# A change to a kernel

A Trainium2 kernel in raw Bass. Each change is traced through the code before it is run; then its result is given, and at the end why.

## The inputs

From the reference program:

~~~python
kernel_name = 'mk_xattn_ffn_d2_seqx_r8_94d4c2'
~~~

The reference program's inputs, by name, type and shape:

~~~text
x: float32 [4, 256, 256]
ctx_2048: float32 [4, 256, 256]
mask_BxSxS2_ff0: float32 [4, 256, 256]
L0_ffn_w_gate_up: float32 [2048, 256]
L0_ffn_w_proj: float32 [256, 1024]
L1_xattn_wq: float32 [256, 256]
L1_xattn_bq: float32 [256]
L1_xattn_wk: float32 [256, 256]
L1_xattn_bk: float32 [256]
L1_xattn_wv: float32 [256, 256]
L1_xattn_bv: float32 [256]
L1_xattn_wo: float32 [256, 256]
L1_xattn_bo: float32 [256]
L1_ffn_ln_w: float32 [256]
L1_ffn_ff_ln_w: float32 [256]
L1_ffn_wq: float32 [256, 2048]
L1_ffn_wk: float32 [256, 512]
L1_ffn_wv: float32 [256, 512]
L1_ffn_wo: float32 [2048, 256]
L1_ffn_wg: float32 [256, 16]
L1_ffn_w1: float32 [16, 256, 256]
L1_ffn_w3: float32 [16, 256, 256]
L1_ffn_w2: float32 [16, 256, 256]
~~~

## The kernel

This version passes the check below. Parts that the changes do not touch are left out, as marked.

~~~python
import concourse.bass as bass
from concourse import mybir
from contextlib import ExitStack
F32 = mybir.dt.float32
F16 = mybir.dt.float16
BF16 = mybir.dt.bfloat16
I32 = mybir.dt.int32
U16 = mybir.dt.uint16
ALU = mybir.AluOpType
ACT = mybir.ActivationFunctionType
AX = mybir.AxisListType
P = 128
B, S, D = 4, 256, 256
TOKENS = B * S
T = TOKENS // P
KB = D // P
TB = S // P
CHUNK = 512
# ... lines 19 to 34 left out
SLOT = 32
XG = XH * SLOT // P
XU = XG * TB
NH, NG, HD = 32, 8, 64
GH = NH // NG
AU = NG * TB
QF = NH * HD
OB = QF // P
NE = 16
TOP_K = 4
WS = 64.0
NEG = -1e30
ARENA = 38912
TILES = NE + TOKENS * TOP_K // P
SLOT0 = 14336
EW = 3 * KB * D
HROW = 2 * D + 2 * NE
YROWS = TOKENS * TOP_K + 1 + TILES * P
GROUP_AT = (TOKENS * 2 + 1, TOKENS * 3 + 1, TOKENS, 0)
# ... lines 54 to 59 stand in the diff
        def sb(name, shape, dt):
            return top.enter_context(nc.sbuf_tensor(name, shape, dt))
        def sem(name):
            return top.enter_context(nc.semaphore(name))
        x = sb("x", [P, T, D], F32)
        xn = sb("xn", [P, T, D], F32)
        work = sb("work", [P, T, D], F32)
        work2 = sb("work2", [P, T, D], F32)
        xt_hi = sb("xt_hi", [P, KB, TOKENS], F16)
        xt_lo = sb("xt_lo", [P, KB, TOKENS], F16)
        ct_hi = sb("ct_hi", [P, B, KB, S], F16)
        ct_lo = sb("ct_lo", [P, B, KB, S], F16)
        ident = sb("ident", [P, P], F32)
        ident_bf = sb("ident_bf", [P, P], BF16)
        ident_h = sb("ident_h", [P, P], F16)
        group_ones = sb("group_ones", [P, P], BF16)
        causal = sb("causal", [P, P], BF16)
# ... lines 77 to 110 left out
        def carver(at, end):
            def carve(shape, dt):
                nonlocal at
                size = 1
                for n in shape:
                    size *= n
                words = size * (4 if dt in (F32, I32) else 2) // 4
                assert at + words <= end, (at, words, end)
                v = arena[:, at:at + words]
                at += words
                if dt != F32:
                    v = v.bitcast(dt)
                names = "abcd"[:len(shape)]
                if len(shape) > 1:
                    v = v.rearrange(f"p ({' '.join(names)}) -> p {' '.join(names)}",
                                    **{n: s for n, s in zip(names, shape)})
                return v
            return carve
# ... lines 129 to 161 left out
        wo_hi = carver(14336, 16384)([OB, D], F16)
        wo_lo = carver(9216, 11264)([OB, D], F16)
        ckv = carver(20480, 22528)
        wkv_hi = ckv([2, KB, NG * HD], F16)
        wkv_lo = ckv([2, KB, NG * HD], F16)
# ... lines 167 to 177 left out
        c2 = carver(28672, 37888)
        masked = c2([2, 4, S], F32)
        xp = c2([2, 4, S], F32)
        xpt = c2([2, TB, 4 * P], F32)
        xnm = c2([4, 4], F32)
        mask = carver(35072, 37120)([B, TB, S], F32)
# ... lines 184 to 205 stand in the diff
        slot_ids = route[:, 0:64].bitcast(F16)
        tile_ids = route[:, 64:88].bitcast(F16)
        first_base = route[:, 97:113]
# ... lines 209 to 222 left out
        order = c6([T * NE], F32)
# ... lines 224 to 228 left out
        place = c6([T * NE], F32)
# ... lines 230 to 237 left out
        index = c6([TILES], I32)
# ... lines 239 to 254 left out
        ps = top.enter_context(nc.psum_tensor("ps", [P, 8, 512], F32))[:, :, :]
        ps_h = ps.bitcast(F16)
# ... lines 257 to 338 left out
        proj = sem("proj")
        rope_parts = sem("rope_parts")
        roped = sem("roped")
        tok_hi = sem("tok_hi")
        tok_split = sem("tok_split")
        kb_zeroed = sem("kb_zeroed")
        v_ready = sem("v_ready")
        tok_transposed = sem("tok_transposed")
        qt_act = sem("qt_act")
        qt_vec = sem("qt_vec")
        a_scores = sem("a_scores")
        a_max = sem("a_max")
        a_exp = sem("a_exp")
        a_pt_trans = sem("a_pt_trans")
        a_pt = sem("a_pt")
        a_pt2 = sem("a_pt2")
        a_o = sem("a_o")
        a_rec = sem("a_rec")
        a_o_read = sem("a_o_read")
        a_norm = sem("a_norm")
        ot_hi_ready = sem("ot_hi_ready")
        wo_out = sem("wo_out")
        x4_added = sem("x4_added")
# ... lines 362 to 394 left out
        y_store = nc.dram_tensor("y_store", (YROWS, D), F32, kind="Internal").ap()
# ... lines 396 to 399 left out
        FW_LAG = 2
        def bank_like(bank, dst):
# ... lines 402 to 411 stand in the diff
                return [(st, a["wq"].rearrange("(k p) h -> k p h", p=P)[i])]
            if i == 2:
                halves = st.rearrange("p (w k h) -> p w k h", w=2, k=KB)
                return [(halves[:, j, :, :], a[n].rearrange("(k p) h -> p k h", p=P)) for j, n in enumerate(("wk", "wv"))]
            o = (i - 3) * (OB // 2)
            return [(st.rearrange("p (o d) -> p o d", d=D),
                     a["wo"].rearrange("(o p) d -> p o d", p=P)[:, o:o + OB // 2, :])]
# ... lines 419 to 425 left out
        def stage_wait(eng, i):
            eng.wait_ge(stage_loaded[i % 2], 16 * sum(FW_DMAS[i % 2:i + 1:2]))
        def load_expert(sp, a, e):
            dst = e_raw[e % 2].rearrange("p (k w h) -> p k w h", k=KB, w=3)
            for j, name in enumerate(("w1", "w3", "w2")):
                src = a[name].rearrange("e (k p) h -> e p k h", p=P)[e]
                sp.dma_start(dst[:, :, j, :], src).then_inc(stage_loaded[e % 2], 16)
# ... lines 433 to 437 left out
        def hidden_weights(slot, half, k):
            at = half * EW + k * 3 * D
            return w_exp[:, slot, at:at + 2 * D]
        def down_weights(slot, half, k):
            at = half * EW + k * 3 * D + 2 * D
            return w_exp[:, slot, at:at + D]
        @block.sync
        def _(sp):
# ... lines 446 to 516 left out
        def _(pool):
# ... lines 518 to 570 left out
            def cross_k_lo(b):
                for g in range(XG):
# ... lines 573 to 576 left out
                    nc.gpsimd.tensor_tensor(kl[:, g, :], ky[:, g, :], kh[:, g, :], ALU.subtract).then_inc(xk_ready, 1)
            pool.wait_ge(xw_loaded, 80)
            nc.gpsimd.tensor_scalar(mask, mask, -1.0, 1.0, ALU.mult, ALU.mult).then_inc(mask_negated, 1)
            def cut_expert(e):
                raw, cut = e_raw[e % 2], e_cut[e % 2]
                pool.wait_ge(stage_loaded[e % 2], 16 * sum(FW_DMAS[e % 2::2]) + 48 * (e // 2 + 1))
                if e >= 2:
                    pool.wait_ge(e_kept[e % 2], 16 * (e // 2))
                for dst in (cut[:, 0:EW], raw):
                    parts = dst.rearrange("p (k c) -> p k c", k=KB)
                    src = raw.rearrange("p (k c) -> p k c", k=KB)
# ... lines 588 to 592 left out
                nc.gpsimd.tensor_tensor(cut[:, EW:2 * EW], raw, cut[:, 0:EW], ALU.subtract).then_inc(e_cut_ready, 1)
# ... lines 594 to 609 left out
            link(nc.gpsimd.tensor_tensor(shifted[:, :], shifted[:, :], meanvar[:, :, 1], ALU.mult))
            link(nc.gpsimd.tensor_scalar(shifted[:, :], shifted[:, :], LN_EPS, 0.0, ALU.add, ALU.add))
# ... lines 612 to 642 stand in the diff
                .then_inc(trash_made, 1)
            for c in range(2):
                ts = slice(c * TC, (c + 1) * TC)
                pool.wait_ge(h_hi_made, c + 1)
                nc.gpsimd.tensor_tensor(hrow[:, ts, D:2 * D], work[:, ts, :], hrow[:, ts, 0:D], ALU.subtract)\
# ... lines 648 to 667 left out
        def _(act):
            for i in range(PIECES):
                act.wait_ge(w0_loaded[i], 16)
                nc.scalar.activation(w_abs[:, i, :], w32[:, i, :], ACT.Abs).then_inc(w0_cast, 1)
                nc.scalar.activation(w_bf[:, i, :], w32[:, i, :], ACT.Copy).then_inc(w0_cast, 1)
            def group_means(i):
                act.wait_ge(w0_sums, i + 1)
                nc.scalar.activation(w_sc[:, i // 4, (i % 4) * 512:(i % 4) * 512 + 512], ps[:, 4 + i % 4, :],
                                     ACT.Copy, scale=1.0 / 64).then_inc(w0_scale, 1)
# ... lines 677 to 684 left out
            for k in range(KB):
                act.wait_ge(q_transposed, k + 1)
                nc.scalar.activation(q_t[:, k, :], ps_bf[:, k, :], ACT.Copy).then_inc(qt_ready, 1)
            nc.scalar.activation(ct_hi[:, :, :, :], ctx32, ACT.Copy, scale=WS).then_inc(ct_hi_ready, 1)
            act.wait_ge(fp8_scale_set, 1)
            for t in range(T):
                act.wait_ge(fp8_product, t + 1)
                for m in range(2):
                    nc.scalar.activation(work[:, t, m * P:(m + 1) * P], ps[:, (t % 4) * 2, m * P:(m + 1) * P],
                                         ACT.Copy, scale=fp8_scale[:, t, 0, m:m + 1]).then_inc(fp8_first, 1)
# ... lines 695 to 719 left out
            for i, dst in enumerate((xwq_hi[:, 0, :], xwq_hi[:, 1, :], xwo_hi[:, :, :])):
                act.wait_ge(x8w_transposed, i + 1)
                nc.scalar.activation(dst, bank_like(4 + i, dst), ACT.Copy, scale=WS).then_inc(xw_hi_ready, 1)
            act.wait_ge(const_loaded, CONSTS)
            nc.scalar.activation(wg_hi[:, :, :], wg[:, :, :], ACT.Copy, scale=WS).then_inc(xw_hi_ready, 1)
            split_hi(1, None)
            act.wait_ge(bq4_ready, 1)
            def cross_hi(b, dst, bank, projected, bias, scale, signal):
                for g in range(XG):
                    act.wait_ge(projected, b * XG + g // 2 * 2 + 2)
                    nc.scalar.activation(dst[:, g, :], ps[:, bank + g // 2, (g % 2) * S:(g % 2) * S + S], ACT.Identity,
                                         bias=bias[:, g:g + 1], scale=scale).then_inc(signal, 1)
            def cross_q(b):
                cross_hi(b, qh, 0, xq_proj, bq4, -0.25 / WS, xq_h)
            def cross_k(b):
                cross_hi(b, kh, 2, xk_proj, bk, 1.0 / (WS * WS), xk_h)
                for g in range(2, XG):
                    nc.scalar.activation(ky[:, g, :], ps[:, 3, (g % 2) * S:(g % 2) * S + S], ACT.Identity,
                                         bias=bk[:, g:g + 1], scale=1.0 / (WS * WS)).then_inc(xk_y2, 1)
            def exponentials(b, i):
                n = b * XU + i
                act.wait_ge(x_masked, n + 1)
                if i >= 2 or not isinstance(b, int) or b:
                    act.wait_ge(x_pt_trans, n - 1)
                for h in range(4):
                    nc.scalar.activation(xp[:, i % 2, h, :], masked[:, i % 2, h, :], ACT.Exp,
                                         bias=xnm[:, i % 4, h:h + 1], scale=-1.0).then_inc(x_exp, 1)
            def cross_attend(b, more):
                def pt_second(u):
                    n = b * XU + u
                    act.wait_ge(x_pt_trans, n + 1)
                    if u >= 2:
                        act.wait_ge(x_o, n - 1)
                    nc.scalar.activation(xpt[:, u % 2, 1, :], ps[:, 5, :], ACT.Copy).then_inc(x_pt2, 1)
# ... lines 754 to 773 left out
            exponentials(0, 0)
            exponentials(0, 1)
            with act.Fori(0, B - 1) as b:
                cross_attend(b, True)
# ... lines 778 to 842 stand in the diff
            act.wait_ge(src_ready, 5)
            row_hi(0)
# ... lines 845 to 847 left out
            nc.scalar.activation(expw, expw, ACT.Exp).then_inc(logits_exp, 1)
            def turned_in(i):
# ... lines 850 to 852 left out
                nc.scalar.activation(xg[:, i % 2, :, :].rearrange("p k q -> p (k q)"), ps_h[:, i % 2, 0:2 * KB * P],
                                     ACT.Copy).then_inc(xg_ready, 1)
            def turned_act(i):
# ... lines 856 to 858 left out
                nc.scalar.activation(act_t[:, i % 2, :, :].rearrange("p k q -> p (k q)"), ps_h[:, 4 + i % 2, 0:2 * KB * P],
                                     ACT.Copy).then_inc(act_t_ready, 1)
            turned_in(0)
            for i in range(TILES):
# ... lines 863 to 872 left out
                nc.scalar.activation(act_hi[:, i % 2, :], ps[:, 2 + i % 2, 0:D], ACT.Copy).then_inc(m_act_hi, 1)
            turned_act(TILES - 1)
        @block.vector
        def _(vec):
# ... lines 877 to 882 left out
            def stat(t, src):
                nc.vector.bn_stats(stats[:, t, :], src[:, t, :]).then_inc(stat_made, 1)
# ... lines 885 to 1112 left out
            def cross_attend(b, more):
# ... lines 1114 to 1131 left out
                for t in range(TB):
                    vec.wait_ge(x_turned_back, b * TB + t + 1)
                    o = ps[:, 4 + t, :].rearrange("p (h d) -> p h d", d=SLOT)
                    nc.vector.reciprocal(xrec[:, t, :].unsqueeze(2), o[:, :, XD:XD + 1]).then_inc(x_rec, 1)
# ... lines 1136 to 1152 left out
            for t in range(T):
# ... lines 1154 to 1156 left out
                if t:
                    vec.wait_ge(xo_added, t)
                    stat(t - 1, x)
            vec.wait_ge(xo_added, T)
            stat(T - 1, x)
            vec.wait_ge(e_cut_ready, NE)
            for i in range(2):
                vec.wait_ge(e_kept[i], 16 * NE // 2)
# ... lines 1165 to 1179 stand in the diff
                                        sin[:, t, 0:half].unsqueeze(1).broadcast_to([P, 8, half]), ALU.mult)
# ... lines 1181 to 1251 stand in the diff
            nc.vector.tensor_tensor(x[:, T - TB:T, :], x[:, T - TB:T, :], xn[:, T - TB:T, :], ALU.add)
            split_lo(4, ff_ln_w)
# ... lines 1254 to 1283 left out
            nc.vector.tensor_tensor(hrow[:, :, 2 * D:].bitcast(F32), by_token(expw),
                                    wsum.unsqueeze(2).broadcast_to(tokens), ALU.mult).then_inc(h_rows, 1)
            vec.wait_ge(counted, 1)
            before = ps[:, 5, 0:T * NE]
# ... lines 1288 to 1376 left out
        def _(pe):
# ... lines 1378 to 1470 left out
            def products(dst, pairs):
                n = 0
                for (ah, al), (bh, bl) in pairs:
                    for l, r in ((ah, bh), (ah, bl), (al, bh)):
                        last = mm(dst, l, r, start=(n == 0), stop=(n == 3 * len(pairs) - 1))
                        n += 1
                return last
# ... lines 1478 to 1574 left out
            for t in range(T):
                rows = slice(t * P, (t + 1) * P)
                if t >= 4:
                    pe.wait_ge(xo_added, t - 3)
                products(ps[:, 4 + t % 4, 0:D],
                         [((xt_hi[:, k, rows], xt_lo[:, k, rows]), (xwo_hi[:, k, :], xwo_lo[:, k, :]))
                          for k in range(KB)]).then_inc(xo_out, 1)
            pe.wait_ge(xo_added, T)
# ... lines 1583 to 1698 stand in the diff
            for t in range(T):
                rows = slice(t * P, (t + 1) * P)
                last = products(ps[:, 4, t * NE:(t + 1) * NE],
                                [((xt_hi[:, k, rows], xt_lo[:, k, rows]), (wg_hi[:, k, :], wg_lo[:, k, :]))
# ... lines 1703 to 1804 left out
    half = HD // 2
# ... lines 1806 to 1841 left out
~~~

## The check

Each version is built for the chip and then run in the instruction-level simulator with its race detector on. The run must end, and the outputs must be finite and agree with the reference within bounds. A version can fail by a data race, a semaphore race, a deadlock, NaN or inf, wrong values, a read of memory that it has not written, or a refusal by the build. The simulator fills memory that was never written with NaN and refuses most reads of bytes that still belong to an earlier tile. The race detector takes semaphore waits and drains, with what follows from them, as order. Queue order serves between TensorE's matmuls and transposes, except in the row-tile case below; on another engine it does not order a compute instruction's write after an earlier compute instruction's read, whatever the distance. It also counts as data races, when nothing orders them, two engines on one PSUM bank and 32-partition quadrant, reads included; two matmuls from different row tiles of one tiling mode into one bank and quadrant; and two Pool instructions in which different Q7 cores both read or both write the same 16 partitions, the cores being counted from each operand's start partition. A wait on an engine's compute instruction covers its earlier compute instructions. Most reads of SBUF or PSUM bytes last written under another tensor's name are refused, padding included.

## Change 1, to the kernel above

~~~diff
--- before.py
+++ after.py
@@ -54,6 +54,40 @@
 GBUF = 8
 AHEAD = 7
 YBUF = 4
+UNITS = B * AU
+KEY, VAL = 0, 5
+def in_place_order():
+    first = [(KEY, 0), (KEY, 1), (1, 0), (1, 1), (VAL, 0), (VAL, 1), (2, 0), (2, 1)]
+    order = [(0, c, t, -1) for c, t in first]
+    own = [(3, 0), (3, 1), (4, 0), (4, 1)]
+    following = [(KEY, 0), (KEY, 1), (VAL, 0), (VAL, 1), (1, 0), (1, 1), (2, 0), (2, 1)]
+    at = [0, 1, 2, 4, 5, 6, 8, 9, 10, 12, 13, 14]
+    for b in range(B):
+        groups = [(b, c, t) for c, t in own] + [(b + 1, c, t) for c, t in following if b + 1 < B]
+        order += [g + (b * AU + u,) for g, u in zip(groups, at)]
+    return order
+SIDE = in_place_order()
+SIDE_BANK = [(7, 6, 5, 2, 1, 0, 7, 6)[n] if n < 8 else 7 for n in range(len(SIDE))]
+ROPES = [n for n, g in enumerate(SIDE) if g[1] != VAL]
+VALS = [n for n, g in enumerate(SIDE) if g[1] == VAL]
+QS = [n for n, g in enumerate(SIDE) if g[1] not in (KEY, VAL)]
+QRING = 4
+def turns_in_order():
+    order = [(0, 0, -1, 4, "act"), (0, 1, -1, 3, "vec"), (1, 0, -1, 4, "act"), (1, 1, -1, 3, "vec"),
+             (2, 0, -1, 4, "act"), (3, 0, -1, 3, "vec")]
+    at = {(2, 0): 0, (2, 1): 1, (3, 0): 2, (3, 1): 3, (4, 0): 4, (4, 1): 6, (1, 0): 12, (1, 1): 14}
+    keys = {(0, 0): 7, (0, 1): 8, (1, 0): 9, (1, 1): 10}
+    later = []
+    for n, (b, c, t, _) in enumerate(SIDE):
+        if n < 4 or c == VAL:
+            continue
+        if c == KEY:
+            later += [(n, h, (b - 1) * AU + keys[t, h]) for h in range(2)]
+        else:
+            later.append((n, 0, (b - 1 if c == 1 else b) * AU + at[c, t]))
+    later.sort(key=lambda r: r[2])
+    return order + [(n, h, u, 4, "vec" if u % 2 else "act") for n, h, u in later]
+TURNS = turns_in_order()
 def build(nc, a, out):
     top = ExitStack()
     with top:
@@ -184,22 +218,21 @@
         xrec = c2([TB, XH], F32)
         c3 = carver(0, 9216)
         qt = c3([NH, S], F16)
-        kat = c3([NG, S], F16)
-        ot_hi, ot_lo = ([c3([OB, P], F16) for _ in range(TB)] for _ in range(2))
+        kat = [c3([NG, S], F16) for _ in range(2)]
+        kbt = [c3([NG, S], F16) for _ in range(2)]
+        ot_hi = c3([4, 2, P], F16)
+        ot_lo = c3([4, 2, P], F16)
         c4 = carver(11264, 14336)
-        kbt = c4([NG, S], F16)
-        ap_ = [c4([GH, S], F32), c4([GH, S], F32)]
+        ap_ = [c4([GH, S], F32) for _ in range(3)]
         c5 = carver(28672, 37888)
-        ap_.append(c5([GH, S], F32))
         yb = c5([2, 512], F32)
         yr = c5([2, 512], F32)
-        q2 = [c5([NH, 2, HD], F16),
-              work2[:, :, :].rearrange("p t d -> p (t d)").bitcast(F16).rearrange("p (h m d) -> p h m d", m=2, d=HD)]
+        q2 = c5([QRING, 8, 2, HD], F16)
         apt = c5([2, TB, GH * P], F32)
         ka, kb2 = ([c5([NG, 2, HD], F16), t[:, 0:2, :, :].rearrange("p b k n -> p (b k n)")
                     .rearrange("p (g m d) -> p g m d", m=2, d=HD)] for t in (ct_hi, ct_lo))
         anm, asum, arec = (tiny[:, i * 16:(i + 1) * 16].rearrange("p (u h) -> p u h", u=4) for i in range(3))
-        av = carver(37888, 38912)([TB, NG * HD], F32)
+        av = [carver(37888, 38912)([TB, NG * HD], F32), c5([TB, NG * HD], F32)]
         e_raw = [t[:, 0:EW // D, :].rearrange("p t d -> p (t d)") for t in (xn, work2)]
         e_cut = [carver(11264 + i * EW, 11264 + i * EW + EW)([2 * EW], F16) for i in range(2)]
         w_exp = carver(SLOT0, ARENA)([NE, 2 * EW], F16)
@@ -402,10 +435,39 @@
             if len(dst.shape) == 2:
                 return ps[:, bank, :]
             return ps[:, bank, :].rearrange("p (k d) -> p k d", k=KB)
-        def turn_bank(n):
-            return (6, 7, 0, 1, 2, 3, 4, 5, 6, 7, 2, 3)[n]
         def heads_bank(bank):
             return ps_h[:, bank, :].rearrange("p (h q) -> p h q", q=P)
+        def ropes_to(n):
+            return sum(m <= n for m in ROPES)
+        def vals_to(n):
+            return sum(m <= n for m in VALS)
+        def turn_of(n, half=0):
+            return [(m, h) for m, h, *_ in TURNS].index((n, half))
+        def read_out(r):
+            who = TURNS[r][4]
+            return (qt_act if who == "act" else qt_vec), sum(x[4] == who for x in TURNS[:r + 1])
+        def turn_target(r):
+            n, half = TURNS[r][:2]
+            b, c, t, _ = SIDE[n]
+            rows = slice(t * P, (t + 1) * P)
+            if c == KEY:
+                return (kbt if half else kat)[b % 2][:, :, rows]
+            return qt[:, c * 8 - 8:c * 8, rows]
+        def turns_at(u):
+            return [r for r, x in enumerate(TURNS) if x[2] == u]
+        def sides_at(u):
+            return [n for n, x in enumerate(SIDE) if x[3] == u]
+        def scores_of(u):
+            if u % TB:
+                return ps[:, 1:3, :].rearrange("p m (h l) -> p m h l", l=S)
+            return ps[:, 0:1, :].rearrange("p m (h l) -> p m h l", l=P)
+        def head_scores(u, h):
+            L = (u % TB + 1) * P
+            if u % TB:
+                return ps[:, 1 + h // 2, (h % 2) * S:(h % 2) * S + L]
+            return ps[:, 0, h * P:h * P + L]
+        def half_heads(n):
+            return q2[:, QS.index(n) % QRING, :, :, :]
         def stage_parts(a, i):
             st = stage[:, i % 2, :]
             if i < 2:
@@ -612,31 +674,35 @@
             nc.gpsimd.tensor_tensor(rstd2[:, :], shifted[:, :], half_neg[:, :], ALU.pow).then_inc(rstd_ready, 1)
             for t in range(TB):
                 nc.gpsimd.memset(kb2[t][:, :, 1, :], 0.0).then_inc(kb_zeroed, 1)
-            def token_lo(b):
-                for t in range(TB):
-                    for c in range(5):
-                        n = t * 5 + c
-                        pool.wait_ge(tok_hi, b * 10 + n + 1)
-                        y = yb[:, n % 2, :].rearrange("p (h d) -> p h d", d=HD)
-                        if c:
-                            q = q2[t][:, c * 8 - 8:c * 8, :, :]
-                            nc.gpsimd.tensor_tensor(q[:, :, 1, :], y, q[:, :, 0, :], ALU.subtract).then_inc(tok_split, 1)
-                        else:
-                            nc.gpsimd.tensor_tensor(kb2[t][:, :, 0, :], y, ka[t][:, :, 0, :], ALU.subtract)\
-                                .then_inc(tok_split, 1)
-            def attend(b, more):
-                for u in range(AU):
-                    L = (u % 2 + 1) * P
-                    pool.wait_ge(a_rec, b * AU + u + 1)
-                    p = ap_[u % 3][:, :, 0:L]
-                    nc.gpsimd.tensor_tensor(p, p, arec[:, u % 4, :].unsqueeze(2).broadcast_to([P, GH, L]), ALU.mult)\
-                        .then_inc(a_norm, 1)
-                if more:
-                    token_lo(b + 1)
-            token_lo(0)
-            with pool.Fori(0, B - 1) as b:
-                attend(b, True)
-            attend(B - 1, False)
+            def token_lo(n):
+                b, c, t, _ = SIDE[n]
+                m = ROPES.index(n)
+                pool.wait_ge(tok_hi, m + 1)
+                y = yb[:, m % 2, :].rearrange("p (h d) -> p h d", d=HD)
+                lo, hi = (kb2[t], ka[t]) if c == KEY else (half_heads(n), half_heads(n))
+                nc.gpsimd.tensor_tensor(lo[:, :, 0 if c == KEY else 1, :], y, hi[:, :, 0, :], ALU.subtract)\
+                    .then_inc(tok_split, 1)
+            def rope_sum(n):
+                m = ROPES.index(n)
+                pool.wait_ge(rope_parts, m + 1)
+                nc.gpsimd.tensor_tensor(yb[:, m % 2, :], yb[:, m % 2, :], yr[:, m % 2, :], ALU.add).then_inc(roped, 1)
+            def normalise(u):
+                L = (u % TB + 1) * P
+                pool.wait_ge(a_rec, u + 1)
+                p = ap_[u % 3][:, :, 0:L]
+                nc.gpsimd.tensor_tensor(p, p, arec[:, u % 4, :].unsqueeze(2).broadcast_to([P, GH, L]), ALU.mult)\
+                    .then_inc(a_norm, 1)
+            for n in sides_at(-1):
+                if n in ROPES:
+                    token_lo(n)
+            for i in range(UNITS + 1):
+                before = [n for n in sides_at(i - 1) if n in ROPES] if i else []
+                for n in before:
+                    rope_sum(n)
+                if i:
+                    normalise(i - 1)
+                for n in before:
+                    token_lo(n)
             root_rms(5)
             pool.wait_ge(src_ready, 5)
             nc.gpsimd.iota(trash_ids, pattern=[[P, TILES]], base=2 * TOKENS + 1, channel_multiplier=1)\
@@ -778,65 +844,67 @@
             cross_attend(B - 1, False)
             split_hi(2, None)
             split_hi(3, ln_w)
-            def token_hi(b, n):
-                t, c = n // 6, n % 6
-                if c == 5:
-                    act.wait_ge(proj, b * 12 + n + 1)
-                    nc.scalar.activation(av[:, t, :], ps[:, c, :], ACT.Copy, scale=1.0 / WS).then_inc(v_ready, 1)
+            def token_hi(n):
+                b, c, t, _ = SIDE[n]
+                if c == VAL:
+                    act.wait_ge(proj, n + 1)
+                    nc.scalar.activation(av[b % 2][:, t, :], ps[:, SIDE_BANK[n], :], ACT.Copy, scale=1.0 / WS)\
+                        .then_inc(v_ready, 1)
                     return
-                m = t * 5 + c
-                act.wait_ge(roped, b * 10 + m + 1)
+                m = ROPES.index(n)
                 y = yb[:, m % 2, :].rearrange("p (h d) -> p h d", d=HD)
-                if c:
-                    last = nc.scalar.activation(q2[t][:, c * 8 - 8:c * 8, 0, :], y, ACT.Copy)
+                if c == KEY:
+                    if b:
+                        act.wait_ge(tok_transposed, turn_of(SIDE.index([g for g in SIDE if g[:3] == (b - 1, c, t)][0]), 1) + 1)
+                    act.wait_ge(roped, m + 1)
+                    nc.scalar.activation(ka[t][:, :, :, :], y.unsqueeze(2).broadcast_to([P, NG, 2, HD]), ACT.Copy)\
+                        .then_inc(tok_hi, 1)
                 else:
-                    last = nc.scalar.activation(ka[t][:, :, :, :], y.unsqueeze(2).broadcast_to([P, NG, 2, HD]), ACT.Copy)
-                last.then_inc(tok_hi, 1)
-            def turned_tokens(b):
-                for n in (0, 3, 6, 9):
-                    t, i = n // 6, n % 6
-                    act.wait_ge(tok_transposed, b * 12 + n + 1)
-                    dst = qt[:, i * 8 - 16:i * 8 - 8, t * P:(t + 1) * P] if i else kat[:, :, t * P:(t + 1) * P]
-                    nc.scalar.activation(dst, heads_bank(turn_bank(n)), ACT.Copy).then_inc(qt_act, 1)
-            def attend(b, more):
-                def pt_second(u):
-                    act.wait_ge(a_pt_trans, b * AU + u + 1)
-                    if u >= 2:
-                        act.wait_ge(a_o, b * AU + u - 1)
-                    nc.scalar.activation(apt[:, u % 2, 1, :], ps[:, 5, :], ACT.Copy).then_inc(a_pt2, 1)
-                def output_hi(u):
-                    act.wait_ge(a_o, b * AU + u + 1)
-                    g, t = u // TB, u % TB
-                    nc.scalar.activation(ot_hi[t][:, g * 2:g * 2 + 2, :].rearrange("p o q -> p (o q)"),
-                                         ps[:, 6 + u % 2, 0:2 * P], ACT.Copy).then_inc(ot_hi_ready, 1)
-                for i in range(AU + 5):
-                    if i >= 5:
-                        output_hi(i - 5)
-                    if 3 <= i < AU + 3 and i % 2 == 0:
-                        pt_second(i - 3)
-                    if i < AU:
-                        n = b * AU + i
-                        L = (i % 2 + 1) * P
-                        act.wait_ge(a_max, n + 1)
-                        if i >= 3:
-                            act.wait_ge(a_pt_trans, n - 2)
-                        for h in range(GH):
-                            nc.scalar.activation(ap_[i % 3][:, h, 0:L],
-                                                 ps[:, (i % 2) * 2 + h // 2, (h % 2) * S:(h % 2) * S + L],
-                                                 ACT.Exp, bias=anm[:, i % 4, h:h + 1],
-                                                 accum_out=asum[:, i % 4, h:h + 1]).then_inc(a_exp, 1)
-                    if more and AU + 1 <= i < AU + 3:
-                        token_hi(b + 1, i - AU - 1)
-                if more:
-                    for n in range(2, 12):
-                        token_hi(b + 1, n)
-                    turned_tokens(b + 1)
-            for n in range(12):
-                token_hi(0, n)
-            turned_tokens(0)
-            with act.Fori(0, B - 1) as b:
-                attend(b, True)
-            attend(B - 1, False)
+                    if QS.index(n) >= QRING:
+                        act.wait_ge(tok_transposed, turn_of(QS[QS.index(n) - QRING]) + 1)
+                    act.wait_ge(roped, m + 1)
+                    nc.scalar.activation(half_heads(n)[:, :, 0, :], y, ACT.Copy).then_inc(tok_hi, 1)
+            def turned_tokens(r):
+                act.wait_ge(tok_transposed, r + 1)
+                nc.scalar.activation(turn_target(r), heads_bank(TURNS[r][3]), ACT.Copy).then_inc(qt_act, 1)
+            def pt_second(u):
+                act.wait_ge(a_pt_trans, u + 1)
+                if u >= 2:
+                    act.wait_ge(a_o, u - 1)
+                nc.scalar.activation(apt[:, u % 2, 1, :], ps[:, 4, :], ACT.Copy).then_inc(a_pt2, 1)
+            def output_hi(u):
+                act.wait_ge(a_o, u + 1)
+                if u >= 4:
+                    act.wait_ge(wo_out, u - 3)
+                nc.scalar.activation(ot_hi[:, u % 4, :, :].rearrange("p o q -> p (o q)"), ps[:, 5, 0:2 * P], ACT.Copy)\
+                    .then_inc(ot_hi_ready, 1)
+            def exponentials(u):
+                L = (u % TB + 1) * P
+                act.wait_ge(a_max, u + 1)
+                if u >= 3:
+                    act.wait_ge(a_pt_trans, u - 2)
+                for h in range(GH):
+                    nc.scalar.activation(ap_[u % 3][:, h, 0:L], head_scores(u, h), ACT.Exp, bias=anm[:, u % 4, h:h + 1],
+                                         accum_out=asum[:, u % 4, h:h + 1]).then_inc(a_exp, 1)
+            for n in sides_at(-1)[:6]:
+                token_hi(n)
+            for r in turns_at(-1):
+                if TURNS[r][4] == "act":
+                    turned_tokens(r)
+            for n in sides_at(-1)[6:]:
+                token_hi(n)
+            for i in range(UNITS + 3):
+                if i >= 3:
+                    output_hi(i - 3)
+                if 2 <= i < UNITS + 2 and i % 2:
+                    pt_second(i - 2)
+                for n in sides_at(i - 1) if i else []:
+                    token_hi(n)
+                for r in turns_at(i - 1) if i else []:
+                    if TURNS[r][4] == "act":
+                        turned_tokens(r)
+                if i < UNITS:
+                    exponentials(i)
             def row_hi(c):
                 ts = slice(c * TC, (c + 1) * TC)
                 nc.scalar.activation(hrow[:, ts, 0:D], work[:, ts, :], ACT.Copy).then_inc(h_hi_made, 1)
@@ -1165,15 +1233,15 @@
             layernorm(3)
             rms_scale(4)
             split_lo(3, ln_w)
-            def rope(b, n):
-                t, c = n // 5, n % 5
-                bank = c
-                vec.wait_ge(proj, b * 12 + t * 6 + c + 1)
-                if n >= 2 or not isinstance(b, int):
-                    vec.wait_ge(tok_split, b * 10 + n - 1)
+            def rope(n):
+                b, c, t, _ = SIDE[n]
+                m = ROPES.index(n)
+                vec.wait_ge(proj, n + 1)
+                if m >= 2:
+                    vec.wait_ge(tok_split, m - 1)
                 hv = "p (h d) -> p h d"
-                src = ps[:, bank, :].rearrange(hv, d=HD)
-                y, r = yb[:, n % 2, :].rearrange(hv, d=HD), yr[:, n % 2, :].rearrange(hv, d=HD)
+                src = ps[:, SIDE_BANK[n], :].rearrange(hv, d=HD)
+                y, r = yb[:, m % 2, :].rearrange(hv, d=HD), yr[:, m % 2, :].rearrange(hv, d=HD)
                 half = HD // 2
                 nc.vector.tensor_tensor(y, src, cos[:, t, :].unsqueeze(1).broadcast_to([P, 8, HD]), ALU.mult)
                 nc.vector.tensor_tensor(r[:, :, 0:half], src[:, :, half:HD],
@@ -1181,71 +1249,67 @@
                 nc.vector.tensor_tensor(r[:, :, half:HD], src[:, :, 0:half],
                                         sin[:, t, half:HD].unsqueeze(1).broadcast_to([P, 8, half]), ALU.mult)\
                     .then_inc(rope_parts, 1)
-                vec.wait_ge(rope_parts, b * 10 + n + 1)
-                nc.vector.tensor_tensor(yb[:, n % 2, :], yb[:, n % 2, :], yr[:, n % 2, :], ALU.add).then_inc(roped, 1)
-            def score_max(b, i):
-                n = b * AU + i
-                L = (i % 2 + 1) * P
-                sp_ = (i % 2) * 2
-                vec.wait_ge(a_scores, n + 1)
-                scores = ps[:, sp_:sp_ + 2, :].rearrange("p m (h l) -> p m h l", l=S)[:, :, :, 0:L]
-                nc.vector.tensor_reduce(anm[:, i % 4, :].rearrange("p (m h) -> p m h", m=2), scores,
+            def rope_whole(n):
+                rope(n)
+                m = ROPES.index(n)
+                vec.wait_ge(rope_parts, m + 1)
+                nc.vector.tensor_tensor(yb[:, m % 2, :], yb[:, m % 2, :], yr[:, m % 2, :], ALU.add).then_inc(roped, 1)
+            def turned_tokens(r):
+                vec.wait_ge(tok_transposed, r + 1)
+                nc.vector.tensor_copy(turn_target(r), heads_bank(TURNS[r][3])).then_inc(qt_vec, 1)
+            def score_max(u):
+                L = (u % TB + 1) * P
+                vec.wait_ge(a_scores, u + 1)
+                scores = scores_of(u)[:, :, :, 0:L]
+                nc.vector.tensor_reduce(anm[:, u % 4, :].rearrange("p (m h) -> p m h", m=u % TB + 1), scores,
                                         AX.X, ALU.max, negate=True).then_inc(a_max, 1)
-            def turned_tokens(b):
-                for n in (1, 2, 4, 5, 7, 8, 10, 11):
-                    if n == 10:
-                        score_max(b, 0)
-                    t, i = n // 6, n % 6
-                    vec.wait_ge(tok_transposed, b * 12 + n + 1)
-                    dst = qt[:, i * 8 - 16:i * 8 - 8, t * P:(t + 1) * P] if i > 1 else kbt[:, :, t * P:(t + 1) * P]
-                    nc.vector.tensor_copy(dst, heads_bank(turn_bank(n))).then_inc(qt_vec, 1)
-            def attend(b, more):
-                for i in range(AU + 5):
-                    if 1 <= i < AU:
-                        score_max(b, i)
-                    if 3 <= i < AU + 3:
-                        u = i - 3
-                        n = b * AU + u
-                        vec.wait_ge(a_pt_trans, n + 1)
-                        if u >= 2:
-                            vec.wait_ge(a_o, n - 1)
-                        nc.vector.tensor_copy(apt[:, u % 2, 0, :], ps[:, 4, :]).then_inc(a_pt, 1)
-                    if 1 <= i <= AU:
-                        u = i - 1
-                        vec.wait_ge(a_exp, GH * (b * AU + u + 1))
-                        nc.vector.reciprocal(arec[:, u % 4, :], asum[:, u % 4, :]).then_inc(a_rec, 1)
-                    if i >= 5:
-                        u = i - 5
-                        n, g, t = b * AU + u, u // TB, u % TB
-                        vec.wait_ge(ot_hi_ready, n + 1)
-                        nc.vector.tensor_tensor(ot_lo[t][:, g * 2:g * 2 + 2, :].rearrange("p o q -> p (o q)"),
-                                                ps[:, 6 + u % 2, 0:2 * P],
-                                                ot_hi[t][:, g * 2:g * 2 + 2, :].rearrange("p o q -> p (o q)"),
-                                                ALU.subtract).then_inc(a_o_read, 1)
-                    if more and AU + 1 <= i < AU + 3:
-                        rope(b + 1, i - AU - 1)
-                if more:
-                    for n in range(2, 5):
-                        rope(b + 1, n)
-                else:
+            def pt_first(u):
+                vec.wait_ge(a_pt_trans, u + 1)
+                if u >= 2:
+                    vec.wait_ge(a_o, u - 1)
+                nc.vector.tensor_copy(apt[:, u % 2, 0, :], ps[:, 3, :]).then_inc(a_pt, 1)
+            def row_reciprocal(u):
+                vec.wait_ge(a_exp, GH * (u + 1))
+                nc.vector.reciprocal(arec[:, u % 4, :], asum[:, u % 4, :]).then_inc(a_rec, 1)
+            def output_lo(u):
+                vec.wait_ge(ot_hi_ready, u + 1)
+                nc.vector.tensor_tensor(ot_lo[:, u % 4, :, :].rearrange("p o q -> p (o q)"), ps[:, 5, 0:2 * P],
+                                        ot_hi[:, u % 4, :, :].rearrange("p o q -> p (o q)"), ALU.subtract)\
+                    .then_inc(a_o_read, 1)
+            def add_attention(b):
+                vec.wait_ge(wo_out, (b + 1) * AU)
+                for t in range(TB):
+                    nc.vector.scalar_tensor_tensor(xn[:, b * TB + t, :], ps[:, 6, t * D:(t + 1) * D], 1.0 / WS,
+                                                   xn[:, b * TB + t, :], ALU.mult, ALU.add).then_inc(x4_added, 1)
+                vec.wait_ge(x4_added, (b + 1) * TB)
+                for t in range(TB):
+                    stat(b * TB + t, xn)
+            for n in sides_at(-1):
+                if n in ROPES:
+                    rope_whole(n)
+            for r in turns_at(-1):
+                if TURNS[r][4] == "vec":
+                    turned_tokens(r)
+            for i in range(UNITS + 3):
+                if 2 <= i < UNITS + 2:
+                    pt_first(i - 2)
+                if 1 <= i <= UNITS:
+                    row_reciprocal(i - 1)
+                if i >= 3:
+                    output_lo(i - 3)
+                if i < UNITS:
+                    score_max(i)
+                if i > AU and i % AU == 3:
+                    add_attention(i // AU - 1)
+                for n in sides_at(i):
+                    if n in ROPES:
+                        rope(n)
+                for r in turns_at(i):
+                    if TURNS[r][4] == "vec":
+                        turned_tokens(r)
+                if i == UNITS:
                     nc.vector.tensor_tensor(x[:, 0:T - TB, :], x[:, 0:T - TB, :], xn[:, 0:T - TB, :], ALU.add)
-                for t in range(TB):
-                    vec.wait_ge(wo_out, b * TB + t + 1)
-                    nc.vector.scalar_tensor_tensor(xn[:, b * TB + t, :], ps[:, 6 + t, 0:D], 1.0 / WS, xn[:, b * TB + t, :],
-                                                   ALU.mult, ALU.add).then_inc(x4_added, 1)
-                    vec.wait_ge(x4_added, b * TB + t + 1)
-                    stat(b * TB + t, xn)
-                    if more:
-                        for n in range(5 + 2 * t, 7 + 3 * t):
-                            rope(b + 1, n)
-                if more:
-                    turned_tokens(b + 1)
-            for n in range(10):
-                rope(0, n)
-            turned_tokens(0)
-            with vec.Fori(0, B - 1) as b:
-                attend(b, True)
-            attend(B - 1, False)
+            add_attention(B - 1)
             vec.wait_ge(x4_added, T)
             aggregate(4)
             rms_scale(5)
@@ -1583,116 +1647,117 @@
             transpose_tokens(3, work)
             pe.wait_ge(xt_ready, 16)
             pe.wait_ge(fw_ready, FW)
-            def project(b, n):
-                t, c = n // 6, n % 6
-                if n >= 6:
-                    if c < 5:
-                        pe.wait_ge(rope_parts, b * 10 + c + 1)
-                    else:
-                        pe.wait_ge(v_ready, b * TB + 1)
-                if 1 <= c < 5:
+            def project(n):
+                b, c, t, _ = SIDE[n]
+                past = [m for m in range(n) if SIDE_BANK[m] == SIDE_BANK[n]]
+                if past and SIDE[past[-1]][1] == VAL:
+                    pe.wait_ge(v_ready, vals_to(past[-1]))
+                elif past:
+                    pe.wait_ge(rope_parts, ropes_to(past[-1]))
+                if c in (KEY, VAL):
+                    w = [(wkv_hi[:, c // 5, k, :], wkv_lo[:, c // 5, k, :]) for k in range(KB)]
+                else:
                     w = [(wq_hi[:, k, (c - 1) * 512:c * 512], wq_lo[:, k, (c - 1) * 512:c * 512]) for k in range(KB)]
-                else:
-                    w = [(wkv_hi[:, c // 5, k, :], wkv_lo[:, c // 5, k, :]) for k in range(KB)]
-                rows = bass.ds((b * TB + t) * P, P) if not isinstance(b, int) else slice((b * TB + t) * P, (b * TB + t + 1) * P)
-                products(ps[:, c, :], [((xt_hi[:, k, rows], xt_lo[:, k, rows]), w[k]) for k in range(KB)])\
+                rows = slice((b * TB + t) * P, (b * TB + t + 1) * P)
+                products(ps[:, SIDE_BANK[n], :], [((xt_hi[:, k, rows], xt_lo[:, k, rows]), w[k]) for k in range(KB)])\
                     .then_inc(proj, 1)
-            def a_score(b, u):
-                n, g, t = b * AU + u, u // TB, u % TB
+            def turn_tokens(r):
+                n, half, _, bank, _ = TURNS[r]
+                b, c, t, _ = SIDE[n]
+                pe.wait_ge(tok_split, ropes_to(n))
+                past = [q for q in range(r) if TURNS[q][3] == bank]
+                if past:
+                    pe.wait_ge(*read_out(past[-1]))
+                if TURNS[r][2] > 2:
+                    pe.wait_ge(a_pt2, (TURNS[r][2] - 1) // 2)
+                for h in range(8):
+                    src = (kb2 if half else ka)[t][:, h, :, :] if c == KEY else half_heads(n)[:, h, :, :]
+                    last = nc.tensor.transpose(ps_h[:, bank, h * P:(h + 1) * P], src.rearrange("p m d -> p (m d)"),
+                                               ident_h[:, :])
+                last.then_inc(tok_transposed, 1)
+            def place(b, c, t):
+                return [g[:3] for g in SIDE].index((b, c, t))
+            def a_score(u):
+                b, g, t = u // AU, u % AU // TB, u % TB
                 L = (t + 1) * P
+                if u < 2:
+                    pe.wait_ge(v_ready, 2)
                 if u >= 2:
-                    pe.wait_ge(a_exp, GH * (n - 1))
+                    pe.wait_ge(a_exp, GH * (u - 1))
+                if g == 0:
+                    for half in range(2):
+                        pe.wait_ge(*read_out(turn_of(place(b, KEY, t), half)))
+                if g % 2 == 0:
+                    pe.wait_ge(*read_out(turn_of(place(b, 1 + g // 2, t))))
                 for h in range(GH):
                     q = qt[:, g * GH + h, t * P:(t + 1) * P]
-                    bank, at = (u % 2) * 2 + h // 2, (h % 2) * S
-                    mm(ps[:, bank, at:at + L], q, kat[:, g, 0:L], start=True, stop=False)
-                    mm(ps[:, bank, at + t * P:at + L], ident_bf[:, :], causal[:, :], start=False, stop=False)
-                    last = mm(ps[:, bank, at:at + L], q, kbt[:, g, 0:L], start=False, stop=True)
+                    dst = head_scores(u, h)
+                    mm(dst, q, kat[b % 2][:, g, 0:L], start=True, stop=False)
+                    mm(dst[:, t * P:L], ident_bf[:, :], causal[:, :], start=False, stop=False)
+                    last = mm(dst, q, kbt[b % 2][:, g, 0:L], start=False, stop=True)
                 last.then_inc(a_scores, 1)
-            def turn_tokens(b):
-                for n in range(12):
-                    t, i = n // 6, n % 6
-                    if i == 0:
-                        pe.wait_ge(tok_split, b * 10 + 5 * t + 5)
-                    if 2 <= n < 7:
-                        pe.wait_ge(rope_parts, b * 10 + n + 4)
-                    elif n == 7:
-                        pe.wait_ge(v_ready, b * TB + TB)
-                    elif n == 8:
-                        pe.wait_ge(qt_act, b * 4 + 1)
-                        pe.wait_ge(qt_vec, b * 8 + 1)
-                    elif n == 10:
-                        pe.wait_ge(qt_act, b * 4 + 2)
-                        pe.wait_ge(qt_vec, b * 8 + 4)
-                        a_score(b, 0)
-                    for h in range(8):
-                        src = q2[t][:, (i - 2) * 8 + h, :, :] if i >= 2 else (kb2 if i else ka)[t][:, h, :, :]
-                        last = nc.tensor.transpose(ps_h[:, turn_bank(n), h * P:(h + 1) * P],
-                                                   src.rearrange("p m d -> p (m d)"), ident_h[:, :])
-                    last.then_inc(tok_transposed, 1)
-            def attend(b, more):
-                pe.wait_ge(qt_act, b * 4 + 4)
-                pe.wait_ge(qt_vec, b * 8 + 8)
-                def a_turn(u):
-                    n, t = b * AU + u, u % TB
-                    pe.wait_ge(a_norm, n + 1)
-                    if u:
-                        pe.wait_ge(a_pt, n)
-                    if t and u > 1:
-                        pe.wait_ge(a_pt2, b * (AU // 2) + u // 2)
+            def a_turn(u):
+                t = u % TB
+                pe.wait_ge(a_norm, u + 1)
+                if u:
+                    pe.wait_ge(a_pt, u)
+                if t:
+                    if u > 1:
+                        pe.wait_ge(a_pt2, u // 2)
+                    past = [r for r in range(len(TURNS)) if TURNS[r][3] == 4 and TURNS[r][2] < u + 2]
+                    pe.wait_ge(*read_out(past[-1]))
+                for k in range(t + 1):
+                    for h in range(GH):
+                        last = nc.tensor.transpose(ps[:, 3 + k, h * P:(h + 1) * P], ap_[u % 3][:, h, k * P:(k + 1) * P],
+                                                   ident[:, :])
+                last.then_inc(a_pt_trans, 1)
+            def a_values(u):
+                b, g, t = u // AU, u % AU // TB, u % TB
+                if g == 0:
+                    pe.wait_ge(v_ready, b * TB + t + 1)
+                pe.wait_ge(a_pt, u + 1)
+                if t:
+                    pe.wait_ge(a_pt2, u // 2 + 1)
+                if u:
+                    pe.wait_ge(a_o_read, u)
+                for pair in range(GH // 2):
                     for k in range(t + 1):
-                        for h in range(GH):
-                            last = nc.tensor.transpose(ps[:, 4 + k, h * P:(h + 1) * P],
-                                                       ap_[u % 3][:, h, k * P:(k + 1) * P], ident[:, :])
-                    last.then_inc(a_pt_trans, 1)
-                def a_values(u):
-                    n, g, t = b * AU + u, u // TB, u % TB
-                    pe.wait_ge(a_pt, n + 1)
-                    if t:
-                        pe.wait_ge(a_pt2, (n + 1) // 2 if isinstance(b, int) else b * (AU // 2) + u // 2 + 1)
-                    if u >= 2:
-                        pe.wait_ge(a_o_read, n - 1)
-                    for pair in range(GH // 2):
-                        for k in range(t + 1):
-                            for half in range(2):
-                                h = pair * 2 + half
-                                last = mm(ps[half * HD:(half + 1) * HD, 6 + u % 2, pair * P:(pair + 1) * P],
-                                          av[:, k, g * HD:(g + 1) * HD], apt[:, u % 2, k, h * P:(h + 1) * P],
-                                          start=(k == 0), stop=(k == t))
-                    last.then_inc(a_o, 1)
-                for i in range(AU + 4):
-                    if 1 <= i < AU:
-                        a_score(b, i)
-                    if 3 <= i < AU + 3:
-                        a_turn(i - 3)
-                    if i >= 4:
-                        a_values(i - 4)
-                    if more and AU <= i < AU + 2:
-                        pe.wait_ge(a_exp, GH * ((b + 1) * AU - 1 + i - AU))
-                        project(b + 1, (i - AU) * 2)
-                        project(b + 1, (i - AU) * 2 + 1)
-                    if more and i == AU + 3:
-                        project(b + 1, 4)
-                        project(b + 1, 5)
-                pe.wait_ge(a_o_read, (b + 1) * AU)
-                for t in range(TB):
-                    if more and t:
-                        project(b + 1, 6)
-                        project(b + 1, 7)
-                    products(ps[:, 6 + t, 0:D], [((ot_hi[t][:, o, :], ot_lo[t][:, o, :]), (wo_hi[:, o, :], wo_lo[:, o, :]))
-                                                 for o in range(OB)]).then_inc(wo_out, 1)
-                if more:
-                    for n in range(8, 12):
-                        project(b + 1, n)
-                    pe.wait_ge(x4_added, (b + 1) * TB)
-                    turn_tokens(b + 1)
-            for n in range(12):
-                project(0, n)
+                        for half in range(2):
+                            h = pair * 2 + half
+                            last = mm(ps[half * HD:(half + 1) * HD, 5, pair * P:(pair + 1) * P],
+                                      av[b % 2][:, k, g * HD:(g + 1) * HD], apt[:, u % 2, k, h * P:(h + 1) * P],
+                                      start=(k == 0), stop=(k == t))
+                last.then_inc(a_o, 1)
+            def out_projection(u):
+                b, g, t = u // AU, u % AU // TB, u % TB
+                pe.wait_ge(a_o_read, u + 1)
+                if u % AU == 0 and b:
+                    pe.wait_ge(x4_added, b * TB)
+                for o in range(2):
+                    hi, lo = ot_hi[:, u % 4, o, :], ot_lo[:, u % 4, o, :]
+                    for l, r in ((hi, wo_hi), (hi, wo_lo), (lo, wo_hi)):
+                        first = u % AU == 0 and o == 0 and l is hi and r is wo_hi
+                        final = u % AU == AU - 1 and o == 1 and l is lo
+                        last = mm(ps[:, 6, t * D:(t + 1) * D], l, r[:, g * 2 + o, :], start=first, stop=final)
+                last.then_inc(wo_out, 1)
+            for n in sides_at(-1):
+                project(n)
             pe.wait_ge(kb_zeroed, TB)
-            turn_tokens(0)
-            with pe.Fori(0, B - 1) as b:
-                attend(b, True)
-            attend(B - 1, False)
+            for r in turns_at(-1):
+                turn_tokens(r)
+            for i in range(UNITS + 3):
+                if 2 <= i < UNITS + 2:
+                    a_turn(i - 2)
+                if i < UNITS:
+                    a_score(i)
+                for n in sides_at(i):
+                    project(n)
+                for r in turns_at(i):
+                    turn_tokens(r)
+                if 2 <= i < UNITS + 2:
+                    a_values(i - 2)
+                if i >= 3:
+                    out_projection(i - 3)
             pe.wait_ge(x4_added, T)
             transpose_tokens(4, work)
             pe.wait_ge(xt_ready, 20)
~~~

### Trace

1. The hunks, in order:
 - Top: adds UNITS, SIDE (projection order), SIDE_BANK, QRING=4 and TURNS (token transposes: bank, unit, reader "act" or "vec").
 - Buffers: kat, kbt and av are doubled; ot_hi/ot_lo become 4-slot rings; three ap_ buffers move into c4; q2 becomes a ring of 4.
 - Helpers: turn_bank is replaced by read_out, turn_target, turns_at, sides_at, scores_of and head_scores.
 - Pool: rope_sum, normalise and token_lo run per unit, unrolled (roped, a_norm, tok_split).
 - ScalarE: token_hi, turned_tokens, pt_second (bank 4), output_hi (bank 5) and exponentials are reordered.
 - VectorE: pt_first (bank 3), row_reciprocal, output_lo, score_max, add_attention (bank 6), rope and turned_tokens.
 - TensorE: project, turn_tokens, a_score (banks 0 to 2), a_turn (3, 4), a_values (5) and out_projection (6).

2. Sizes. AU = NG*TB = 16, so UNITS = 64.
 - c3: qt 4096 words, kat 2*1024, kbt 2*1024, ot_hi 512, ot_lo 512. The total is 9216, exactly its range.
 - c4: 3*1024 = 3072, exactly 11264..14336.
 - c5: 1024+1024+2048+2048+512+512+1024 = 8192 of 9216.
 The carver asserts hold.

3. SIDE and TURNS by hand.
 - For b = 0, entries 0 to 7 are at unit -1, on banks 7,6,5,2,1,0,7,6. Then (3,0)@0, (3,1)@1, (4,0)@2, (4,1)@4, and the next batch at 5 to 14.
 - The first six TURNS use banks 4,3,4,3,4,3 with readers act,vec,act,vec,act,vec. The later ones, all on bank 4, are (2,0)@0, (2,1)@1, (3,0)@2, (3,1)@3, (4,0)@4 and so on.
 - Their reader is `"vec" if u % 2 else "act"`, so even units are read by ScalarE and odd units by VectorE.

4. Are the startup banks free before attention takes them?
 - Banks 0 and 1 held values; a_score(0) and a_score(1) have `pe.wait_ge(v_ready, 2)`.
 - Bank 2 held n=3. Turn 5 waits `tok_split` for it, and a_score waits for turns that follow it, so its rope is over.
 - Bank 5 is first written by a_values(0) after a_pt reaches 1, a VectorE increment behind every startup rope. Bank 6 is first accumulated after a_o_read reaches 1, later still on VectorE.

5. Do the two column halves of bank 6 accumulate properly? `first` is true only at u%16==0, o==0, hi by wo_hi. That clears the bits of the whole bank over its quadrants. The t=1 half then overwrites on its first matmul and adds afterwards. The Trainium skill's PSUM page gives this idiom for disjoint columns: the start flag only on the first matmul issued in the bank. Before the next batch, `pe.wait_ge(x4_added, b * TB)` holds the clear.

6. Do the rings and doubled buffers get overwritten early? av[(b+1)%2] is written after the projection at unit 16b+8, and a_values of batch b-1 ended at trip 16b+1. The q2 ring waits for the turn of the entry four earlier. Each qt slice is rewritten only behind a tok_transposed increment that TensorE issues after the old reads. No overlap appears.

7. Bank 4 is shared by token turns and by the second half of the transposed probabilities. Do the waits cover both directions? A token turn at unit U>2 waits `a_pt2 >= (U-1)//2`. For U=3 that is 1, and a_turn(1), issued on trip 3 before it, is the only odd one so far. In the other direction a_turn, for odd u, builds `past` from turns with `TURNS[r][2] < u + 2` and waits `read_out(past[-1])`. As data ordering this is complete. The remaining question is whether the reader can reach that increment.

8. Trip 3 on TensorE begins with a_turn(1).
 - It waits a_norm >= 2, then a_pt >= 1. Since t=1, it takes `past` over units below 3. The last such entry is (3,0) at unit 2, whose reader is "act".
 - ScalarE increments in TURNS: startup gives 3, unit 0 gives the 4th, unit 2 the 5th. Unit 1 belongs to VectorE. So TensorE waits `qt_act >= 5` before the transposes that raise a_pt_trans to 2.

9. Who raises qt_act to 5? ScalarE does, in `for r in turns_at(i - 1) if i else []`, for unit 2 on its trip i=3.
 - Its trip 3 runs in program order: output_hi(0), then `if 2 <= i < UNITS + 2 and i % 2: pt_second(i - 2)`, then token_hi, then turned_tokens.
 - pt_second(1) starts with `act.wait_ge(a_pt_trans, u + 1)`, that is a_pt_trans >= 2.
 - TensorE needs qt_act 5 to issue the increment to 2, and ScalarE needs a_pt_trans 2 before it can issue the fifth qt_act. This is a cycle.

10. Could anything else raise either semaphore? Only the last transpose of a_turn increments a_pt_trans: a_turn(0) gives 1, a_turn(1) gives 2. Only ScalarE's turned_tokens increments qt_act; VectorE's raises qt_vec. Trip 2 of ScalarE handles unit 1, which has no act entry, so the count stays at 4. Both waits stand in their own engine's stream, so neither can be passed.

11. Does execution get as far as trip 3?
 - On trip 2 TensorE does a_turn(0): t=0, so no turn wait, and a_norm 1 comes from Pool trip 1. It then does a_score(2), which waits a_exp >= 4 from ScalarE trip 0, and project(0,4,0).
 - The unit 2 turn needs tok_split for (3,0). Its rope is on VectorE trip 0, its sum on Pool trip 1, token_hi on ScalarE trip 1 and token_lo on Pool trip 1. It also waits the unit 1 turn, read by VectorE on trip 1.
 - a_values(0) needs a_pt 1 from VectorE trip 2. Nothing there depends on the cycle, and a_norm 2 comes from Pool trip 2 behind ScalarE trip 1. Trip 3 is reached.

12. Would VectorE make the same knot? Its turns are read on trip i=U, before pt_first of the next trip, so odd units are safe. Even units fail again at each later place, such as unit 4 with a_turn(3), but the first one already stops everything.

13. The sync engine's waits on wo_out or similar are left out, so they are not judged.

14. Weighing: space, banks, rings and accumulation close. The wait of step 8 against the order in step 9 is a cycle on every schedule, at the second probability transpose, and no race was found before it. The forecast is a deadlock between TensorE and ScalarE.

Verdict before the run: it deadlocks (chance of passing: 4 in 100).

### Result

The version deadlocked.

~~~text
DeadlockException: Deadlock detected!
simulate(): machine quiescent with 58 timeline(s) still parked — deadlock:
  core 0 I-1718: parked on SemWait { wait: SyncWait { sync_type: semaphore, id: 196, ant_name: Some("a_pt_trans"), wait_mode: sem_ge_imm, wait_value: Some(2), wait_reg: None }, receive_overhead_ns: 8 }
  core 0 I-176: parked on SemWait { wait: SyncWait { sync_type: semaphore, id: 183, ant_name: Some("proj"), wait_mode: sem_ge_imm, wait_value: Some(48), wait_reg: None }, receive_overhead_ns: 0 }
  core 0 I-4049: parked on SemWait { wait: SyncWait { sync_type: semaphore, id: 196, ant_name: Some("a_pt_trans"), wait_mode: sem_ge_imm, wait_value: Some(2), wait_reg: None }, receive_overhead_ns: 7 }
  core 0 I-548: parked on SemWait { wait: SyncWait { sync_type: semaphore, id: 200, ant_name: Some("a_rec"), wait_mode: sem_ge_imm, wait_value: Some(3), wait_reg: None }, receive_overhead_ns: 35 }
[cut]
~~~

## Trying a fix

Steps 8 to 10 found this fault. The lines parked on a_pt_trans at 2 fit ScalarE's pt_second(1) and VectorE's pt_first(1), a_rec at 3 fits Pool's normalise(2), and proj at 48 counts all of SIDE. The message is cut before any qt_act line.

~~~diff
--- before.py
+++ after.py
@@ -897,6 +897,4 @@
                 if i >= 3:
                     output_hi(i - 3)
-                if 2 <= i < UNITS + 2 and i % 2:
-                    pt_second(i - 2)
                 for n in sides_at(i - 1) if i else []:
                     token_hi(n)
@@ -904,4 +902,6 @@
                     if TURNS[r][4] == "act":
                         turned_tokens(r)
+                if 2 <= i < UNITS + 2 and i % 2:
+                    pt_second(i - 2)
                 if i < UNITS:
                     exponentials(i)
~~~

ScalarE now reads the turn of unit i-1 before it waits for a_turn(i-2), at every odd trip. The token_hi and turned_tokens calls moved ahead need only work of trip i-1 and Pool's rope_sum, so no new cycle appears; token turns still wait for a_pt2. Counts and buffers do not change. The main risk is a left-out sync wait on wo_out, whose total rises from 8 to 64, or on arena space whose layout moved. Chance of passing: 66 in 100.

The patched version passed the check.

The run confirms that the wait cycle is gone and that the loop finishes with values in bounds; it was not run on a chip. The patch cures the fault and keeps the change whole. It adds some order: on odd trips `pt_second`, and `a_values` behind it, now also wait for the token work of the unit before. The feared `wo_out` wait was a guess at left-out lines and did not show as a failure.

## Why change 1 failed

Each engine meets the waits of its own stream in program order, so an increment that stands behind a wait cannot help to satisfy it. The Trainium skill's page on debugging hangs names unsatisfiable waits as a cause of hangs, so a chip would hang too. The earlier kernel had a similar `pt_second`, but its token turns came after the attention loop, so the two never met.

The trace in hindsight. Steps 8 to 10 decided it and hold. Step 1 miscounts one move: two of the three `ap_` buffers were in c4 already, and only the third moves there, from c5. The forecast does not rest on it. Step 12's claim about later places recounts: unit 4 is the last entry below 5 for `a_turn(3)` and was read on ScalarE's trip 5, after `pt_second(3)`. The patched version reorders the one loop that all odd trips run, so those places are mended as well. Step 11 is supported by the value 2 in the message. Step 13 left the sync engine unjudged; the parked wait for `proj` 48 fits a victim, as SIDE has 8+16+24 = 48 projections, and its engine is not printed. The carver asserts of step 2 held, since the kernel was built and ran. Most of what steps 4 to 7 close lies past the point where the first run stopped, but the patched version keeps those buffers, banks and waits, and it passed.

To carry over. When two interleaved pipelines share a buffer, such as a PSUM bank here, follow every new cross-engine wait to the trip and the position in the producer's stream where it is met, and check what that producer waits for just before it. Here the reader chosen by unit parity landed behind the very wait that it had to release.
